# GRU conditioning, latent attention, block memory, and ternary gated feed-forward layer

A Trainium2 kernel in raw Bass, and a series of changes to it. Each change is traced through the code, then its result is given.

The kernel runs as a sequence of blocks in which each engine has its own instruction queue and every cross-engine dependency inside a block is a named counting semaphore. After a short block of input projections comes a GRU over 512 steps, with weight folding and further input projections threaded between the steps. The attention block loops over 4 batches and 16 heads: TensorE projects queries, scores four query tiles into banks 0 to 2, transposes the probabilities and multiplies by the values into bank[6]. VectorE takes row maxima, normalises and rotates queries, ScalarE runs the Exp and most of the PSUM copies, and Pool streams feed-forward weight pieces in and their ternary form out to tern_scratch. Later blocks read a block-wise memory and run the gated feed-forward layer with the ternary weights.

## The inputs

The reference program's inputs, by name, type and shape:

~~~text
x: float32 [4, 512, 512]
cond_2048: float32 [4, 512]
L0_cond_W_ih: float32 [512, 1536]
L0_cond_W_hh: float32 [512, 1536]
L0_cond_b_ih: float32 [1536]
L0_cond_b_hh: float32 [1536]
L0_attn_w_q_a: float32 [512, 384]
L0_attn_q_a_ln: float32 [384]
L0_attn_w_q_b: float32 [384, 3072]
L0_attn_w_kv_a: float32 [512, 192]
L0_attn_kv_a_ln: float32 [128]
L0_attn_w_kv_b: float32 [128, 4096]
L0_attn_w_out: float32 [2048, 512]
L0_cond2_rms_weight: float32 [512]
L0_cond2_Wk: float32 [512, 512]
L0_cond2_Wo: float32 [512, 512]
L0_cond2_ln_gamma: float32 [512]
L0_cond2_ln_beta: float32 [512]
L0_ffn_W_up: float32 [2048, 512]
L0_ffn_W_gate: float32 [2048, 512]
L0_ffn_W_down: float32 [512, 2048]
~~~

## The kernel

This version passes the check below. Parts that the changes do not touch are left out, as marked.

~~~python
from contextlib import ExitStack
import concourse.bass as bass
import numpy as np
from concourse import mybir
F32 = mybir.dt.float32
F32R = mybir.dt.float32r
BF16 = mybir.dt.bfloat16
ACT = mybir.ActivationFunctionType
ALU = mybir.AluOpType
AX_X = mybir.AxisListType.X
P = 128
B, T, D = 4, 512, 512
C = D // P
G3 = 3
NH = 16
QL, KL = 384, 128
DN, DR, DV = 128, 64, 128
QC = QL // P
NT = T // P
F = 2048
FT = F // P
CH = 16
U = 8
BODIES = T // U
NG = 3
TS = P // B
TILES = T // TS
FIRST = 2
GI_BODIES = NG * (TILES - FIRST)
FOLD_BODIES = NH
TW = 4 * F // (B * NH)
NBLK, BLK = 8, T // 8
QSCALE = float(1.0 / np.sqrt(DN + DR))
RMS_EPS = 1e-6
TERN_EPS = 1e-8
KEY0 = [0, 128, 384, 768]
ORDER = [1, 0, 2, 3]
PT0 = [0, 512, 1024, 896]
def build(nc, a):
    x_t, x_rows = a["x_t"], a["x_rows"]
    gi_scratch = nc.dram_tensor("gi_scratch", [TILES, B, TS, NG * 512], F32, kind="Internal").ap()
    gi_tiles = gi_scratch.rearrange("i b s n -> i (b s) n")
    wqk_scratch = nc.dram_tensor("wqk_scratch", [NH, P, QC * P], F32, kind="Internal").ap()
    tern_scratch = nc.dram_tensor("tern_scratch", [3, P, 4 * F], F32, kind="Internal").ap()
    with ExitStack() as ctx:
        def sem(name):
            return ctx.enter_context(nc.semaphore(name))
        def sb(stack, name, shape, dt=F32):
            return stack.enter_context(nc.sbuf_tensor(name, shape, dt))
        bank = [ctx.enter_context(nc.psum_tensor(f"bank{i}", [P, 512], F32)) for i in range(8)]
# ... lines 51 to 64 left out
        with ExitStack() as st:
# ... lines 66 to 77 left out
            with nc.Block() as block:
                @block.sync
                def _(sp):
                    for c in range(C):
                        sp.dma_start(w_ih[:, c], a["w_ih"][:, c]).then_inc(ld_wih, 16)
                        if c == 0:
                            sp.dma_start(xt_first[:], x_t[0:FIRST].rearrange("i p c n -> p i c n")
                                         ).then_inc(ld_first, 16)
                    sp.dma_start(ident[:], a["ident"]).then_inc(ld_const, 16)
                    sp.dma_start(gbias[:], a["b_ih"].to_broadcast([P, NG * 512])).then_inc(ld_bias, 16)
                    sp.dma_start(gbias2[:], a["b_hh"].to_broadcast([P, NG * 512])).then_inc(ld_bias, 16)
                    sp.dma_start(w_hh[:], a["w_hh"]).then_inc(ld_gru, 16)
                    sp.wait_ge(ld_const, 16)
                    for i in range(FIRST):
                        sp.wait_ge(first_added, i + 1)
                        sp.dma_start(gi_tiles[i], gi_first[:, i % 2]).then_inc(first_stored[i % 2], 16)
                    for u in range(2):
                        sp.wait_ge(first_stored[u], 16 * (FIRST // 2))
                @block.gpsimd
                def _(pool):
                    pool.memset(ones[:], 1.0)
                    pool.memset(minus_half[:], -0.5)
                    pool.memset(gates_in[:], 0.0)
                @block.tensor
                def _(pe):
                    pe.wait_ge(ld_wih, 16 * C)
                    pe.wait_ge(ld_first, 16)
                    for i in range(FIRST):
                        if i >= 2:
                            pe.wait_ge(first_added, i - 1)
                        for c in range(C):
                            for n in range(NG):
                                mm = pe.matmul(bank[3 * (i % 2) + n][:], xt_first[:, i, c], w_ih[:, c, n * 512:n * 512 + 512],
                                               start=(c == 0), stop=(c == C - 1))
                        mm.then_inc(first_mm, 1)
                @block.vector
                def _(dve):
                    dve.wait_ge(ld_bias, 32)
                    gb = gbias[:].rearrange("p (j g n) -> p j g n", j=4, g=G3)
                    gb2 = gbias2[:].rearrange("p (j g n) -> p j g n", j=4, g=G3)
                    for g in range(2):
                        dve.tensor_tensor(gb[:, :, g], gb[:, :, g], gb2[:, :, g], ALU.add).then_inc(bias_ready, 1)
                    dve.wait_ge(bias_ready, 2)
                    for i in range(FIRST):
                        dve.wait_ge(first_mm, i + 1)
                        if i >= 2:
                            dve.wait_ge(first_stored[i % 2], 16 * (i // 2))
                        for n in range(NG):
                            add = dve.tensor_tensor(gi_first[:, i % 2, n * 512:n * 512 + 512], bank[3 * (i % 2) + n][:],
                                                    gbias[:, n * 512:n * 512 + 512], ALU.add)
                        add.then_inc(first_added, 1)
        with gru as st:
# ... lines 130 to 146 left out
            HALVES = (slice(0, P // 2), slice(P // 2, P))
# ... lines 148 to 170 left out
            NC = T // CH
            FOLD0 = GI_BODIES
            LAST0 = FOLD0 + FOLD_BODIES
            with nc.Block() as block:
                @block.sync
                def _(sp):
                    sp.dma_start(b_hn[:], a["b_hn"]).then_inc(ld_gru, 16)
                    sp.dma_start(h[:], a["h0"]).then_inc(ld_gru, 16)
                    sp.dma_start(gi_out[:, 0:1], a["zero_col"]).then_inc(gi_stored, 16)
                    sp.dma_start(wqk_out[:, 0:1], a["zero_col"]).then_inc(qk_stored, 16)
                    def load_chunk(k):
                        for j in range(4):
# ... lines 183 to 195 left out
                    def gi_body(i):
                        common(i)
                        sp.wait_ge(gi_added, i + 2)
                        sp.dma_start(gi_tiles[FIRST + i // NG, :, bass.ds((i % NG) * 512, 512)], gi_out[:]
                                     ).then_inc(gi_stored, 16)
                        sp.wait_ge(gi_stored, i * 16 + 32)
# ... lines 202 to 238 left out
                @block.gpsimd
                def _(pool):
                    ring = gates_in[:].rearrange("p k t n -> p (k t) n")
                    pool.wait_ge(ld_gates, 64)
                    for v in range(2):
                        pool.tensor_copy(n_gate[:, v, :], ring[:, v, 2 * P:]).then_inc(n_staged, 1)
                    with pool.Fori(0, T // 2 - 1) as i:
                        for v in range(2):
                            pool.wait_ge(ld_gates, ((i * 2 + v + 2) // CH) * 64 + 64)
                            pool.wait_ge(nin_done, i * 2 + v + 2)
                            pool.tensor_copy(n_gate[:, v, :], ring[:, (i * 2 + v + 2) % (2 * CH), 2 * P:]
                                             ).then_inc(n_staged, 1)
                @block.tensor
                def _(pe):
                    def step(i, v):
# ... lines 254 to 257 left out
                        pe.wait_ge(rh_done, now)
                        pe.matmul(bank_rn[:, 0:P], ident[:], gates[:, 0:P], start=True, stop=False,
                                  skip_group_check=True)
                        pe.matmul(bank_rn[:, P:2 * P], ident[:], b_hn[:], start=False, stop=False,
                                  skip_group_check=True)
                        pe.wait_ge(z_sig, now)
                        pe.matmul(bank_z[:, 0:P], ident[:], gates[:, P:2 * P], start=True, stop=False,
                                  skip_group_check=True)
                        for c in range(C):
                            if c % 2 == 0:
                                pe.wait_ge(ht_done[c // 2], now)
                            for j in range(4):
                                mm = pe.matmul(bank_rn[32 * j:32 * j + B, 0:2 * P], h_t[:, 32 * c:32 * c + B],
                                               w_hh[:, c, j, 0:2 * P], start=False, stop=(c == C - 1),
                                               skip_group_check=True)
                        mm.then_inc(rn_mm, 1)
                        for c in range(C):
                            for j in range(4):
                                mm = pe.matmul(bank_z[32 * j:32 * j + B, 0:P], h_t[:, 32 * c:32 * c + B],
                                               w_hh[:, c, j, 2 * P:], start=False, stop=(c == C - 1),
                                               skip_group_check=True)
                        mm.then_inc(z_mm, 1)
                    pe.wait_ge(ld_gru, 48)
                    with pe.Fori(0, GI_BODIES) as i:
                        for v in range(U):
# ... lines 283 to 286 left out
                            if 2 <= v < 2 + C:
                                c = v - 2
                                mm = pe.matmul(bank_gi[:], xt_in[:, c], w_ih[:, c, bass.ds((i % NG) * 512, 512)],
                                               start=(c == 0), stop=(c == C - 1))
                                if c == C - 1:
                                    mm.then_inc(gi_mm, 1)
                    with pe.Fori(0, FOLD_BODIES) as head:
                        for v in range(U):
                            step(head + FOLD0, v)
                            if v == 2:
                                pe.wait_ge(ld_fold, head * 16 + 16)
                                pe.wait_ge(qk_out, head + 1)
                                for m in range(QC):
                                    mm = pe.matmul(bank_qk[:, m * P:m * P + P], fold_in[:, m * P:m * P + P],
                                                   fold_in[:, QL:QL + KL], start=True, stop=True)
                                mm.then_inc(qk_mm, 1)
                            if v == 3:
                                pe.wait_ge(vo_out, head + 1)
                                pe.matmul(bank_vo[:], fold_in[:, QL + KL:QL + KL + DV], fold_in[:, QL + KL + DV:],
                                          start=True, stop=True).then_inc(vo_mm, 1)
                    with pe.Fori(LAST0, BODIES) as i:
                        for v in range(U):
                            step(i, v)
                @block.scalar
                def _(act):
                    act.wait_ge(ld_gru, 48)
                    act.activation(r[:], b_hn[:], ACT.Sigmoid).then_inc(r_sig, 1)
                    act.activation(z[:], b_hn[:], ACT.Sigmoid).then_inc(z_sig, 1)
                    act.activation(n[:], b_hn[:], ACT.Tanh).then_inc(hist_done, 1)
                    act.wait_ge(r_sig, 1)
                    act.wait_ge(z_sig, 1)
                    act.wait_ge(hist_done, 1)
                    with act.Fori(0, BODIES) as i:
                        for v in range(U):
                            t = i * U + v
                            act.wait_ge(rn_mm, t + 1)
                            act.activation(r[:], bank_rn[:, 0:P], ACT.Sigmoid).then_inc(r_sig, 1)
                            act.wait_ge(z_mm, t + 1)
                            act.activation(z[:], bank_z[:, 0:P], ACT.Sigmoid).then_inc(z_sig, 1)
                            act.wait_ge(nin_done, t + 2)
                            act.activation(n[:], n_in[:], ACT.Tanh).then_inc(n_tanh, 1)
                            act.wait_ge(ht_done[1], t + 2)
                            act.activation(hist[:, :, :, t].rearrange("p b c -> p c b"),
                                           h_t[:].rearrange("p (c q) -> p c q", c=C)[:, :, 0:B],
                                           ACT.Copy).then_inc(hist_done, 1)
                @block.vector
                def _(dve):
                    def step(i, v):
# ... lines 335 to 342 left out
                        dve.wait_ge(n_tanh, t + 1)
                        for q, half in enumerate(HALVES):
                            dve.scalar_tensor_tensor(zn[:, half], z[:, half], 1.0, n[:, half], ALU.subtract,
                                                     ALU.mult).then_inc(zn_done[q], 1)
# ... lines 347 to 355 left out
                        if v == 0:
                            dve.wait_ge(ld_raw, i * 16 + 16)
                            dve.tensor_reduce(abs_part[:, i, :], raw[:], AX_X, ALU.add, apply_absolute_value=True
                                              ).then_inc(abs_done, 1)
                    dve.wait_ge(ld_gru, 48)
# ... lines 361 to 364 left out
                    dve.memset(wvo[:, 0, 0:1], 0.0).then_inc(vo_out, 1)
                    for q, half in enumerate(HALVES):
                        dve.transpose(h_t[:, half], h[:, half]).then_inc(ht_done[q], 1)
                    for stand_in in (nin_done, rh_done, gi_added, qk_out, vo_out):
                        dve.wait_ge(stand_in, 1)
                    with dve.Fori(0, GI_BODIES) as i:
                        for v in range(U):
                            step(i, v)
                            if v == 6:
                                dve.wait_ge(gi_mm, i + 1)
                                dve.wait_ge(gi_stored, i * 16 + 16)
                                dve.tensor_tensor(gi_out[:], bank_gi[:], gbias[:, bass.ds((i % NG) * 512, 512)], ALU.add
                                                  ).then_inc(gi_added, 1)
                    with dve.Fori(0, FOLD_BODIES) as head:
# ... lines 379 to 390 left out
        with ExitStack() as st:
# ... lines 392 to 413 left out
            prob = sb(st, "prob", [P, 10 * P])
            prob_t = sb(st, "prob_t", [P, 10 * P])
            negmax = sb(st, "negmax", [P, NT])
            psum_row = sb(st, "psum_row", [P, NT])
            pinv = sb(st, "pinv", [P, NT])
            o_t = sb(st, "o_t", [P, NH, T])
            raw_piece = sb(st, "raw_piece", [P, 3, TW])
            below = sb(st, "below", [P, 3, TW])
            tern_piece = sb(st, "tern_piece", [P, 3, TW], F32R)
            abs_sum = sb(st, "abs_sum", [P, 3])
            limits = sb(st, "limits", [P, 2, 3])
            ld_att = sem("ld_att")
            ld_head = sem("ld_head")
            ld_rot = sem("ld_rot")
            ld_x1 = sem("ld_x1")
            lat_mm = sem("lat_mm")
            raw_done = sem("raw_done")
            rotk = sem("rotk")
            sq_done = sem("sq_done")
# ... lines 433 to 441 left out
            kvr_mm = sem("kvr_mm")
            kvr_done = sem("kvr_done")
            proj_mm = sem("proj_mm")
            rot_mm = sem("rot_mm")
            qt_done = sem("qt_done")
            qrot_done = sem("qrot_done")
            s_mm = sem("s_mm")
            max_done = sem("max_done")
            exp_done = sem("exp_done")
            inv_done = sem("inv_done")
            norm_done = sem("norm_done")
            tr_mm = sem("tr_mm")
            ptA = sem("ptA")
            ptB = sem("ptB")
            pv_mm = sem("pv_mm")
            o_done = sem("o_done")
            y_mm = sem("y_mm")
            abs_total = sem("abs_total")
            abs_mm = sem("abs_mm")
            limit_step = sem("limit_step")
            ld_piece = sem("ld_piece")
            below_done = sem("below_done")
            tern_done = sem("tern_done")
            tern_stored = sem("tern_stored")
            y_done = sem("y_done")
            def score_out(q):
                return (bank[1][:, 3 * P:], bank[2][:, 0:2 * P], bank[1][:, 0:3 * P], bank[0][:])[q]
            def turn_out(k):
                return (bank[3][:], bank[5][:, 0:3 * P], bank[7][:, 0:2 * P], bank[5][:, 3 * P:])[k]
            with nc.Block() as block:
                @block.sync
                def _(sp):
                    for dst, src in ((w_qa, "w_qa"), (w_kva, "w_kva"), (rope, "rope"), (rope_q, "rope_q"), (dup, "dup"),
                                     (ident_bf, "ident_bf"), (causal, "causal"), (ln_q, "ln_q"), (ln_kv, "ln_kv")):
                        sp.dma_start(dst[:], a[src]).then_inc(ld_att, 16)
                    def load_head(head):
                        sp.dma_start(head_w[:], wqk_scratch[head]).then_inc(ld_head, 16)
                    def load_rot(pair):
                        sp.dma_start(rot_w[:], a["w_rope"][pair]).then_inc(ld_rot, 16)
                    load_head(0)
                    load_rot(0)
                    with sp.Fori(0, B) as b:
                        sp.wait_ge(lat_mm, b * 5 + 5)
                        sp.dma_start(x1[:, b], x_rows[b]).then_inc(ld_x1, 16)
                        with sp.Fori(0, NH // 2) as pair:
                            sp.wait_ge(rot_mm, b * (NH // 2) + pair + 1)
                            load_rot((pair + 1) % (NH // 2))
                            for v in range(2):
                                g = b * NH + pair * 2 + v
                                sp.wait_ge(proj_mm, g + 1)
                                load_head((pair * 2 + v + 1) % NH)
                    sp.wait_ge(ld_head, 16 * (B * NH + 1))
                    sp.wait_ge(ld_rot, 16 * (B * NH // 2 + 1))
                @block.tensor
                def _(pe):
                    def project(g):
                        pe.wait_ge(ld_head, g * 16 + 16)
                        for m in range(QC):
                            mm = pe.matmul(bank[4][:], head_w[:, m * P:m * P + P], q_lat[:, m, :],
                                           start=(m == 0), stop=(m == QC - 1))
                        mm.then_inc(proj_mm, 1)
                    def project_rot(pair):
                        pe.wait_ge(ld_rot, pair * 16 + 16)
                        for m in range(QC):
                            mm = pe.matmul(bank[6][:], rot_w[:, m * P:m * P + P], q_lat[:, m, :],
                                           start=(m == 0), stop=(m == QC - 1))
                        mm.then_inc(rot_mm, 1)
                    def scores(g, v):
                        pe.wait_ge(qt_done, g + 1)
                        pe.wait_ge(qrot_done, g + 2 - v)
                        for q in ORDER:
                            nk = (q + 1) * P
                            out = score_out(q)
                            pe.matmul(out, q_t[:, q * P:q * P + P], kv_t[:, 0:nk],
                                      start=True, stop=False, skip_group_check=True)
                            pe.matmul(out[:, q * P:nk], ident_bf[:], causal[:], start=False, stop=False,
                                      skip_group_check=True)
                            mm = pe.matmul(out, q_rot[:, v, q * P:q * P + P], k_rot[:, 0:nk],
                                           start=False, stop=True, skip_group_check=True)
                            if q != 0:
                                mm.then_inc(s_mm, 2 if q == 2 else 1)
                    def turn(g):
                        for i, q in enumerate(ORDER):
                            pe.wait_ge(norm_done, g * NT + i + 1)
                            for k in range(q + 1):
                                tr = pe.transpose(turn_out(k)[:, (q - k) * P:(q - k + 1) * P],
                                                  prob[:, KEY0[q] + k * P:KEY0[q] + k * P + P], ident[:])
                        tr.then_inc(tr_mm, 1)
                    def values(g):
                        pe.wait_ge(ptA, g * 2 + 1)
                        for i, k in enumerate((0, 1, 3, 2)):
                            if i == 1:
                                pe.wait_ge(ptB, g + 1)
                            if i == 3:
                                pe.wait_ge(ptA, g * 2 + 2)
                            mm = pe.matmul(bank[6][:, k * P:], kv_rows[:, k, :], prob_t[:, PT0[k]:PT0[k] + (NT - k) * P],
                                           start=(i == 0), stop=(i == NT - 1), skip_group_check=True)
                        mm.then_inc(pv_mm, 1)
                    pe.wait_ge(abs_total, 1)
                    pe.matmul(bank[7][:, 0:3], ones[:], abs_sum[:], start=True, stop=True).then_inc(abs_mm, 1)
                    pe.wait_ge(ld_att, 16 * 9)
                    pe.wait_ge(limit_step, 1)
                    with pe.Fori(0, B) as b:
                        for m in range(QC):
                            for c in range(C):
                                mm = pe.matmul(bank[m][:], w_qa[:, c, m * P:m * P + P], hist[:, b, c, :],
# ... lines 548 to 554 left out
                        pe.wait_ge(sq_done, b * 4 + 4)
                        for i, ms in enumerate((range(QC), range(QC, QC + 1))):
                            for q in range(NT):
                                for m in ms:
# ... lines 559 to 561 left out
                        pe.wait_ge(rotk, b + 1)
                        pe.matmul(bank[4][:], dup[:], k_rot[:], start=True, stop=True).then_inc(kdup_mm, 1)
                        for i in range(2):
                            pe.wait_ge(diag_done, b * 2 + i + 1)
                            pe.matmul(bank[6 + i][:], ones[:], rms_diag[:, i, :], start=True, stop=True
                                      ).then_inc(spread_mm, 1)
                        pe.wait_ge(lat_done, b * 4 + 4)
                        for k in range(NT):
                            tr = pe.transpose(bank[3][:, k * P:k * P + P], kv_t[:, k * P:k * P + P], ident[:])
                        tr.then_inc(kvr_mm, 1)
                        pe.wait_ge(krot_done, b + 1)
                        project(b * NH)
                        project_rot(b * (NH // 2))
                        pe.wait_ge(kvr_done, b + 1)
                        scores(b * NH, 0)
                        with pe.Fori(0, NH // 2 - 1) as pair:
                            for v in range(2):
                                g = b * NH + pair * 2 + v
                                project(g + 1)
                                if v == 1:
                                    pe.wait_ge(o_done, g)
                                    project_rot(b * (NH // 2) + pair + 1)
                                turn(g)
                                scores(g + 1, (v + 1) % 2)
                                values(g)
                        g = b * NH + NH - 2
                        project(g + 1)
                        turn(g)
                        scores(g + 1, 1)
                        values(g)
                        turn(g + 1)
# ... lines 593 to 597 left out
                                               start=(hd == 0), stop=(hd == NH - 1))
                            mm.then_inc(y_mm, 1)
                        pe.wait_ge(y_done, b * NT + NT)
                @block.gpsimd
                def _(pool):
                    def load_piece(i):
                        pool.dma_start(raw_piece[:], a["ffn"][:, :, bass.ds(i * TW, TW)].rearrange("w p n -> p w n")
                                       ).then_inc(ld_piece, 16)
                    load_piece(0)
                    pool.dma_start(below[:, 0, 0:1], a["zero_col"]).then_inc(tern_stored, 16)
                    with pool.Fori(0, B) as b:
                        pool.wait_ge(rms_a, b * 2 + 2)
                        flat = rms[:].rearrange("p i q -> p (i q)")
                        pool.tensor_tensor(flat, flat, minus_half[:, 0:1].to_broadcast([P, 2 * NT]), ALU.pow
                                           ).then_inc(rms_b, 1)
                        with pool.Fori(0, NH) as hd:
                            g = b * NH + hd
                            pool.wait_ge(tern_done, g + 1)
                            pool.dma_start(tern_scratch[:, :, bass.ds(g * TW, TW)].rearrange("w p n -> p w n"),
                                           tern_piece[:].bitcast(F32)).then_inc(tern_stored, 16)
                            load_piece((g + 1) % (B * NH))
                    pool.wait_ge(ld_piece, 16 * (B * NH + 1))
                    pool.wait_ge(tern_stored, 16 * (B * NH + 1))
                @block.scalar
                def _(act):
                    def head(g):
                        for i, q in enumerate(ORDER):
                            nk = (q + 1) * P
                            act.wait_ge(max_done, g * NT + (3 if q == 0 else i + 1))
                            act.activation(prob[:, KEY0[q]:KEY0[q] + nk], score_out(q), ACT.Exp,
                                           bias=negmax[:, q:q + 1], scale=1.0,
                                           accum_out=psum_row[:, q:q + 1]).then_inc(exp_done, 1)
                    def copy_q(g):
                        act.wait_ge(proj_mm, g + 1)
                        act.activation(q_t[:], bank[4][:], ACT.Copy).then_inc(qt_done, 1)
                    def turned(g):
                        act.wait_ge(tr_mm, g + 1)
                        for k in (0, 2):
                            act.activation(prob_t[:, PT0[k]:PT0[k] + (NT - k) * P], turn_out(k), ACT.Copy
                                           ).then_inc(ptA, 1)
                    def keep_o(g, hd):
                        act.wait_ge(pv_mm, g + 1)
                        act.activation(o_t[:, hd, :], bank[6][:], ACT.Copy).then_inc(o_done, 1)
                    with act.Fori(0, B) as b:
                        for m in range(QC):
                            act.wait_ge(raw_done, b * 4 + m + 1)
                            act.activation(sq[:, m, :], q_raw[:, m, :], ACT.Square).then_inc(sq_done, 1)
                        act.wait_ge(raw_done, b * 4 + 4)
                        act.activation(sq[:, QC, :], kv_raw[:], ACT.Square).then_inc(sq_done, 1)
                        act.wait_ge(kdup_mm, b + 1)
                        act.activation(k_rot[:], bank[4][:], ACT.Copy).then_inc(krot_done, 1)
                        act.wait_ge(kvr_mm, b + 1)
                        act.activation(kv_rows[:].rearrange("p k n -> p (k n)"), bank[3][:], ACT.Copy
                                       ).then_inc(kvr_done, 1)
                        copy_q(b * NH)
                        head(b * NH)
                        with act.Fori(0, NH - 1) as hd:
                            g = b * NH + hd
                            copy_q(g + 1)
                            turned(g)
                            head(g + 1)
                            keep_o(g, hd)
                        g = b * NH + NH - 1
                        turned(g)
                        keep_o(g, NH - 1)
                @block.vector
                def _(dve):
                    def head(g):
                        def normalise(i):
                            q = ORDER[i]
                            nk = (q + 1) * P
                            dve.wait_ge(exp_done, g * NT + i + 1)
                            dve.reciprocal(pinv[:, q:q + 1], psum_row[:, q:q + 1]).then_inc(inv_done, 1)
                            dve.wait_ge(inv_done, g * NT + i + 1)
                            dve.tensor_scalar(prob[:, KEY0[q]:KEY0[q] + nk], prob[:, KEY0[q]:KEY0[q] + nk],
                                              pinv[:, q:q + 1], None, ALU.mult).then_inc(norm_done, 1)
                        for i, q in enumerate(ORDER):
                            dve.wait_ge(s_mm, g * NT + i + 1)
                            dve.tensor_reduce(negmax[:, q:q + 1], score_out(q), AX_X, ALU.max,
                                              negate=True).then_inc(max_done, 1)
                            if i > 1:
                                normalise(i - 2)
                        normalise(NT - 2)
                        normalise(NT - 1)
                    def turned(g):
                        dve.wait_ge(tr_mm, g + 1)
                        dve.tensor_copy(prob_t[:, PT0[1]:PT0[1] + NT * P], bank[5][:]).then_inc(ptB, 1)
                    def rotate_q(pair):
                        dve.wait_ge(rot_mm, pair + 1)
                        for v in range(2):
                            rows = slice(v * DR, v * DR + DR)
                            for i in range(2):
                                mul = dve.tensor_tensor(q_rot[i * DR:i * DR + DR, v, :], bank[6][rows, :],
                                                        rope_q[rows, i, :], ALU.mult)
                            mul.then_inc(qrot_done, 1)
                    def ternary(g):
                        dve.wait_ge(ld_piece, g * 16 + 16)
                        for w in range(3):
                            ins = dve.tensor_scalar(below[:, w, :], raw_piece[:, w, :], limits[:, 1, w:w + 1], None,
                                                    ALU.is_lt)
                        ins.then_inc(below_done, 1)
                        dve.wait_ge(below_done, g + 1)
                        dve.wait_ge(tern_stored, g * 16 + 16)
                        for w in range(3):
                            ins = dve.scalar_tensor_tensor(tern_piece[:, w, :], raw_piece[:, w, :], limits[:, 0, w:w + 1],
                                                           below[:, w, :], ALU.is_gt, ALU.subtract)
                        ins.then_inc(tern_done, 1)
                    dve.tensor_reduce(abs_sum[:], abs_part[:].rearrange("p i w -> p w i"), AX_X, ALU.add
                                      ).then_inc(abs_total, 1)
                    dve.wait_ge(abs_mm, 1)
                    dve.tensor_scalar(w_scale[:], bank[7][:, 0:3], 1.0 / (D * F), TERN_EPS, ALU.mult, ALU.add
                                      ).then_inc(limit_step, 1)
                    dve.wait_ge(limit_step, 1)
                    dve.wait_ge(tern_stored, 16)
                    for i, factor in enumerate((0.5, -0.5)):
                        dve.tensor_scalar(limits[:, i, :], w_scale[:], factor, None, ALU.mult).then_inc(limit_step, 1)
                    dve.wait_ge(limit_step, 3)
                    dve.wait_ge(ld_att, 16 * 9)
                    dve.tensor_scalar(ln_q[:], ln_q[:], QSCALE, None, ALU.mult).then_inc(lnq_scaled, 1)
                    dve.wait_ge(lnq_scaled, 1)
                    with dve.Fori(0, B) as b:
                        for m in range(QC):
                            dve.wait_ge(lat_mm, b * 5 + m + 1)
# ... lines 721 to 724 left out
                        dve.tensor_tensor(k_rot[:], bank[4][:], rope[:], ALU.mult).then_inc(rotk, 1)
                        for i, width in enumerate((QL, KL)):
                            dve.wait_ge(ss_mm, b * 2 + i + 1)
                            dve.tensor_scalar(rms[:, i], bank[5 + i][:, 0:NT], 1.0 / width, RMS_EPS, ALU.mult, ALU.add
# ... lines 729 to 766 left out
        NB = B * NBLK
        with ExitStack() as st:
# ... lines 769 to 791 left out
            with nc.Block() as block:
                @block.sync
                def _(sp):
                    for dst, src in ((wk_t[:], a["wk_t"]), (wo_t[:], a["wo_t"]), (block_sel[:], a["block_sel"]),
                                     (batch_mask[:], a["batch_mask"]), (batch_row[:], a["batch_row"]),
                                     (key_w[:], a["key_w"].to_broadcast([NB, D])),
                                     (query[:], a["query"].to_broadcast([NB, D])),
                                     (gamma_t[:], a["gamma_t"]), (beta_t[:], a["beta_t"])):
                        sp.dma_start(dst, src).then_inc(ld_c2, 16)
                    for i in range(4):
                        for w in range(2):
                            sp.dma_start(tern[w][:].bitcast(F32).rearrange("p (c e) -> p c e", c=C)[:, :, i * 512:i * 512 + 512],
                                         tern_scratch[w].rearrange("p (c e) -> p c e", c=C)[:, :, i * 512:i * 512 + 512]
                                         ).then_inc(ld_tern[i], 16)
                        sp.dma_start(tern[2][:, i * F:(i + 1) * F].bitcast(F32), tern_scratch[2][:, i * F:(i + 1) * F]
                                     ).then_inc(ld_tern[i], 16)
                @block.tensor
                def _(pe):
                    pe.wait_ge(ld_c2, 16 * 9)
                    for b in range(B):
                        for q in range(NT):
                            for c in range(C):
                                at = c * NB + b * NBLK + 2 * q
                                mm = pe.matmul(bank[0][:, at:at + 2], x1[:, b, q, c * P:c * P + P], block_sel[:],
                                               start=True, stop=True)
                    mm.then_inc(pe_step, 1)
                    pe.wait_ge(dve_step, 1)
                    for c in range(C):
                        pe.matmul(bank[1][0:NB, :], blocks_t[:, c, :], wk_t[:, c, :], start=(c == 0), stop=(c == C - 1))
                    for c in range(C):
                        mm = pe.transpose(bank[2][0:NB, c * P:c * P + P], blocks_t[:, c, :], ident[:])
                    mm.then_inc(pe_step, 1)
                    pe.wait_ge(dve_step, 7)
                    pe.transpose(bank[3][0:1, 0:NB], stat[:, 3:4], ident[0:NB, 0:NB]).then_inc(pe_step, 1)
                    pe.wait_ge(dve_step, 12)
                    pe.matmul(bank[4][0:NB, 0:1], row[0:1, 2, :], ones[0:1, 0:1], start=True, stop=True
                              ).then_inc(pe_step, 1)
                    pe.wait_ge(dve_step, 13)
                    for c in range(C):
                        mm = pe.matmul(bank[5][:, c * B:c * B + B], blocks[:, c * P:c * P + P], pick[:],
                                       start=True, stop=True)
                    mm.then_inc(pe_step, 1)
                    pe.wait_ge(dve_step, 14)
                    for c in range(C):
                        mm = pe.matmul(bank[6][0:B, :], mix_t[:, c * B:c * B + B], wo_t[:, c, :],
                                       start=(c == 0), stop=(c == C - 1))
                    mm.then_inc(pe_step, 1)
                    pe.wait_ge(dve_step, 15)
                    for b in range(B):
                        mm = pe.matmul(bank[b][:], batch_row[:, b * P:b * P + P], proj[:], start=True, stop=True)
                    mm.then_inc(pe_step, 1)
                @block.gpsimd
                def _(pool):
                    pool.wait_ge(dve_step, 6)
                    pool.tensor_tensor(stat[:, 2:3], stat[:, 2:3], minus_half[0:NB, :], ALU.pow).then_inc(pool_step, 1)
                @block.scalar
                def _(act):
                    act.wait_ge(dve_step, 2)
                    act.activation(junk[:], keys[:], ACT.Square, accum_out=stat[:, 0:1]).then_inc(act_step, 1)
                    act.wait_ge(dve_step, 9)
                    act.activation(row[0:1, 1, :], row[0:1, 0, :], ACT.Exp).then_inc(act_step, 1)
# ... lines 853 to 891 left out
        with ExitStack() as st:
# ... lines 893 to 900 left out
            LN_STEPS = 4 * NT + 1
            LN_AT = [FT - 3 - 3 * (NT - q) for q in range(NT)]
# ... lines 903 to 924 left out
            with nc.Block() as block:
                @block.sync
                def _(sp):
                    sp.dma_start(y_out[:, 0, 0:1], a["zero_col"]).then_inc(y_stored, 16)
                    with sp.Fori(0, B) as g:
                        sp.wait_ge(y_scaled, g * NT + NT + 1)
                        sp.dma_start(out_rows[g], y_out[:]).then_inc(y_stored, 16)
                    sp.wait_ge(y_stored, 16 * B + 16)
                @block.tensor
                def _(pe):
                    def expand(g, e):
# ... lines 936 to 938 left out
                        for w, out in ((up_w, up), (gate_w, gate)):
                            for c in range(C):
                                if e == 0 and w is up_w:
                                    pe.wait_ge(x_split, g * 2 * C + 2 * c + 2)
                                for half, part in enumerate((x_hi, x_lo)):
                                    mm = pe.matmul(out[:], w[:, c, e * P:e * P + P], part[:, c, :],
                                                   start=(c == 0 and half == 0), stop=(c == C - 1 and half == 1))
# ... lines 946 to 971 left out
                def _(act):
                    with act.Fori(0, B) as g:
                        for c in range(C):
                            act.wait_ge(xn_t, g * C + c + 1)
                            if c >= 2:
                                act.wait_ge(x_split, g * 2 * C + 2 * (c - 1))
                            act.activation(xg[:, c % 2, :], bank[4 + c][:], ACT.Identity, bias=beta_t[:, c:c + 1],
                                           scale=gamma_t[:, c:c + 1]).then_inc(xg_done, 1)
                        for e in range(FT):
                            act.wait_ge(up_mm, g * FT + e + 1)
                            if e >= 2:
                                act.wait_ge(hid_done, g * FT + e)
                            act.activation(act_up[:, e % 2, :], bank[4 + 2 * (e % 2)][:], ACT.Silu,
                                           scale=w_scale[:, 0:1]).then_inc(silu_done, 1)
                            act.wait_ge(hid_done, g * FT + e + 2)
                            if e >= 2:
                                act.wait_ge(down_mm, g * FT + e - 1)
                            act.activation(h_hi[:, e % 2, :], hid[:, e % 2, :], ACT.Copy).then_inc(hhi_done, 1)
                @block.vector
                def _(dve):
# ... lines 992 to 1003 left out
                    def ask_rstd():
                        dve.tensor_scalar(rstd[:], mv[:, :, 1], RMS_EPS, None, ALU.add).then_inc(ln_step, 1)
                    def normalise(g):
                        dve.wait_ge(rstd_done, g + 1)
                        for q in range(NT):
                            dve.tensor_scalar(xn[:, q, :], xn[:, q, :], mv[:, q, 0:1], rstd[:, q:q + 1], ALU.subtract,
                                              ALU.mult).then_inc(ln_step, 1)
# ... lines 1011 to 1041 left out
                @block.gpsimd
                def _(pool):
                    with pool.Fori(0, B + 1) as g:
                        pool.wait_ge(ln_step, g * LN_STEPS + 3 * NT + 1)
                        pool.tensor_tensor(rstd[:], rstd[:], minus_half[:, 0:1].to_broadcast([P, NT]), ALU.pow
                                           ).then_inc(rstd_done, 1)
# ... lines 1048 to 1066 left out
def kernel(x, cond_2048, L0_cond_W_ih, L0_cond_W_hh, L0_cond_b_ih, L0_cond_b_hh, L0_attn_w_q_a, L0_attn_q_a_ln,
# ... lines 1068 to 1072 left out
    def np32(v):
        return np.ascontiguousarray(np.asarray(v))
    def tiles(w):
        return w.reshape(-1, P, w.shape[-1]).transpose(1, 0, 2)
# ... lines 1077 to 1122 left out
    aps = {k: nc.dram_tensor(f"in_{k}", v.shape, mybir.dt.from_np(v.dtype), kind="ExternalInput").ap()
           for k, v in arrays.items()}
    aps["out"] = nc.dram_tensor("out_0", [B, T, D], F32, kind="ExternalOutput").ap()
# ... lines 1126 to 1129 left out
~~~

## The check

Each version is built for the chip and then run in the instruction-level simulator with its race detector on. The run must end, and the outputs must be finite and agree with the reference within bounds. A version can fail by a data race (a PSUM bank conflict among them), a semaphore race, a deadlock, NaN or inf, wrong values, a read of memory that it has not written, or a refusal by the build. The simulator fills memory that was never written with NaN and refuses most reads of bytes that still belong to an earlier tile.

## Change 1, to the kernel above

~~~diff
--- before.py
+++ after.py
@@ -420,6 +420,7 @@
             raw_piece = sb(st, "raw_piece", [P, 3, TW])
             below = sb(st, "below", [P, 3, TW])
             tern_piece = sb(st, "tern_piece", [P, 3, TW], F32R)
+            spare = sb(st, "spare", [P, 1])
             abs_sum = sb(st, "abs_sum", [P, 3])
             limits = sb(st, "limits", [P, 2, 3])
             ld_att = sem("ld_att")
@@ -463,6 +464,7 @@
             below_done = sem("below_done")
             tern_done = sem("tern_done")
             tern_stored = sem("tern_stored")
+            tern_free = sem("tern_free")
             y_done = sem("y_done")
             def score_out(q):
                 return (bank[1][:, 3 * P:], bank[2][:, 0:2 * P], bank[1][:, 0:3 * P], bank[0][:])[q]
@@ -508,7 +510,7 @@
                         mm.then_inc(rot_mm, 1)
                     def scores(g, v):
                         pe.wait_ge(qt_done, g + 1)
-                        pe.wait_ge(qrot_done, g + 2 - v)
+                        pe.wait_ge(qrot_done, g + 1)
                         for q in ORDER:
                             nk = (q + 1) * P
                             out = score_out(q)
@@ -604,7 +606,7 @@
                         pool.dma_start(raw_piece[:], a["ffn"][:, :, bass.ds(i * TW, TW)].rearrange("w p n -> p w n")
                                        ).then_inc(ld_piece, 16)
                     load_piece(0)
-                    pool.dma_start(below[:, 0, 0:1], a["zero_col"]).then_inc(tern_stored, 16)
+                    pool.memset(below[:], 0.0).then_inc(tern_free, 1)
                     with pool.Fori(0, B) as b:
                         pool.wait_ge(rms_a, b * 2 + 2)
                         flat = rms[:].rearrange("p i q -> p (i q)")
@@ -616,14 +618,15 @@
                             pool.dma_start(tern_scratch[:, :, bass.ds(g * TW, TW)].rearrange("w p n -> p w n"),
                                            tern_piece[:].bitcast(F32)).then_inc(tern_stored, 16)
                             load_piece((g + 1) % (B * NH))
+                            pool.wait_ge(tern_stored, g * 16 + 16)
+                            pool.memset(spare[:], 0.0).then_inc(tern_free, 1)
                     pool.wait_ge(ld_piece, 16 * (B * NH + 1))
-                    pool.wait_ge(tern_stored, 16 * (B * NH + 1))
                 @block.scalar
                 def _(act):
                     def head(g):
                         for i, q in enumerate(ORDER):
                             nk = (q + 1) * P
-                            act.wait_ge(max_done, g * NT + (3 if q == 0 else i + 1))
+                            act.wait_ge(max_done, g * NT + i + 1)
                             act.activation(prob[:, KEY0[q]:KEY0[q] + nk], score_out(q), ACT.Exp,
                                            bias=negmax[:, q:q + 1], scale=1.0,
                                            accum_out=psum_row[:, q:q + 1]).then_inc(exp_done, 1)
@@ -675,9 +678,8 @@
                             dve.wait_ge(s_mm, g * NT + i + 1)
                             dve.tensor_reduce(negmax[:, q:q + 1], score_out(q), AX_X, ALU.max,
                                               negate=True).then_inc(max_done, 1)
-                            if i > 1:
-                                normalise(i - 2)
-                        normalise(NT - 2)
+                            if i > 0:
+                                normalise(i - 1)
                         normalise(NT - 1)
                     def turned(g):
                         dve.wait_ge(tr_mm, g + 1)
@@ -697,7 +699,7 @@
                                                     ALU.is_lt)
                         ins.then_inc(below_done, 1)
                         dve.wait_ge(below_done, g + 1)
-                        dve.wait_ge(tern_stored, g * 16 + 16)
+                        dve.wait_ge(tern_free, g + 1)
                         for w in range(3):
                             ins = dve.scalar_tensor_tensor(tern_piece[:, w, :], raw_piece[:, w, :], limits[:, 0, w:w + 1],
                                                            below[:, w, :], ALU.is_gt, ALU.subtract)
@@ -708,7 +710,7 @@
                     dve.tensor_scalar(w_scale[:], bank[7][:, 0:3], 1.0 / (D * F), TERN_EPS, ALU.mult, ALU.add
                                       ).then_inc(limit_step, 1)
                     dve.wait_ge(limit_step, 1)
-                    dve.wait_ge(tern_stored, 16)
+                    dve.wait_ge(tern_free, 1)
                     for i, factor in enumerate((0.5, -0.5)):
                         dve.tensor_scalar(limits[:, i, :], w_scale[:], factor, None, ALU.mult).then_inc(limit_step, 1)
                     dve.wait_ge(limit_step, 3)
~~~

The change gates ternary's writes of tern_piece on a new Pool-driven tern_free, loosens the qrot_done wait in scores and the max_done wait in ScalarE's head, and runs normalise one query tile behind. Two things are to be checked: whether ScalarE's Exp for q == 0 and VectorE's tensor_reduce for q == 2 never access bank[1] together, and whether rotate_q finishes reading bank[6] before values overwrites it.

`score_out` puts q == 0 in `bank[1][:, 3 * P:]` and q == 2 in `bank[1][:, 0:3 * P]`: one bank, all 128 partitions. VectorE's reduction for q == 0 brings max_done to 4g + 2, `normalise(0)` awaits exp_done 4g + 1, the Exp of q == 1, and then the reduction for q == 2 reads bank[1]. ScalarE's Exp for q == 0 now waits on `g * NT + i + 1`, which is 4g + 2. Its own increment is first awaited by `normalise(1)`, behind the q == 2 reduction. So neither read waits for the other, and the Trainium skill's page "PSUM — Partial Sum Buffer" counts two reads in one bank and quadrant as a collision.

`rotate_q(1)` raises qrot_done to 3 after v == 0 and to 4 after v == 1, both reading bank[6]. `scores(2, 0)` now passes at 3, and the first matmul of `values(1)` waits only on ptA before it overwrites bank[6]: a second race. It stands behind `turn(1)`, which needs head 1's norm_done, so the bank[1] pair of head 0 is met first.

Verdict: it fails with a data race.

Result: the version failed with a data race.

~~~text
PsumBankConflict: PSUM bank conflict (core 0): DVE READ(bank1) and the earlier Activation READ(bank1) both use PSUM bank 1, partitions 0-31, and nothing orders them: the earlier instruction is Activation instruction #2060 and engine DVE is only synchronized with Activation instructions through #2059. Two engines may not access one 2048-byte PSUM bank within the same 32-partition quadrant at the same time, reads included and whether or not their bytes overlap (here partitions 0-127 on Activation and 0-127 on DVE): the bank is one single-ported RAM per partition and the hardware does not arbitrate. On trn2 the NEFF runs to completion and NRT reports TRAINIUM_NC_ERROR_TYPE_PSUM_COLLISION (NRT_EXEC_COMPLETED_WITH_ERR, code 1004), a colliding read can return corrupted data and a colliding Activation or DVE write is mostly dropped; measured for every pairing of a PE write, an Activation read or write and a DVE read or write in one block, clean across quadrants and across banks. Order the two with a semaphore wait, or put them on different banks. (neuron-cc's scheduler fences such pairs, in a pass concourse does not run; Tile serializes the accesses to each PSUM bank.)
[cut]
~~~

## Change 2, to the kernel above

~~~diff
--- before.py
+++ after.py
@@ -675,9 +675,8 @@
                             dve.wait_ge(s_mm, g * NT + i + 1)
                             dve.tensor_reduce(negmax[:, q:q + 1], score_out(q), AX_X, ALU.max,
                                               negate=True).then_inc(max_done, 1)
-                            if i > 1:
-                                normalise(i - 2)
-                        normalise(NT - 2)
+                            if i > 0:
+                                normalise(i - 1)
                         normalise(NT - 1)
                     def turned(g):
                         dve.wait_ge(tr_mm, g + 1)
~~~

The change makes VectorE's head normalise each query tile one iteration after its maximum instead of two. Two things are to be checked: whether the exp_done count that normalise(i - 1) awaits can be reached with only the max_done increments issued by then, and whether normalise still runs once for every index in order, so that inv_done and norm_done keep their counts.

With `ORDER = [1, 0, 2, 3]`, the reduction of trip i brings max_done to 4g + i + 1. `normalise(0)` runs in trip 1 and awaits exp_done 4g + 1; that Exp needs max_done 4g + 1, issued in trip 0. `normalise(1)` runs in trip 2 and awaits 4g + 2; the Exp for q == 0 needs max_done 4g + 3, which trip 2's own reduction issues ahead of the call. `normalise(2)` in trip 3 needs an Exp gated at 4g + 3, and the call after the loop needs one gated at 4g + 4. Each wait is met by increments already queued.

The calls are `normalise(i - 1)` for i = 1, 2, 3 and then `normalise(NT - 1)`: indices 0, 1, 2, 3, once each. inv_done and norm_done rise by four per head, in the order in which `turn` waits on `g * NT + i + 1`.

The Exp for q == 0 still waits for the q == 2 reduction, a head's last VectorE read of bank[1], and normalise touches SBUF only, so no score bank is shared in time.

Verdict: it passes the check.

Result: the version passed the check.

## Change 3, to the kernel above

~~~diff
--- before.py
+++ after.py
@@ -478,8 +478,13 @@
                         sp.dma_start(head_w[:], wqk_scratch[head]).then_inc(ld_head, 16)
                     def load_rot(pair):
                         sp.dma_start(rot_w[:], a["w_rope"][pair]).then_inc(ld_rot, 16)
+                    def load_piece(i):
+                        sp.dma_start(raw_piece[:], a["ffn"][:, :, bass.ds(i * TW, TW)].rearrange("w p n -> p w n")
+                                     ).then_inc(ld_piece, 16)
                     load_head(0)
                     load_rot(0)
+                    load_piece(0)
+                    sp.dma_start(below[:, 0, 0:1], a["zero_col"]).then_inc(tern_stored, 16)
                     with sp.Fori(0, B) as b:
                         sp.wait_ge(lat_mm, b * 5 + 5)
                         sp.dma_start(x1[:, b], x_rows[b]).then_inc(ld_x1, 16)
@@ -490,8 +495,14 @@
                                 g = b * NH + pair * 2 + v
                                 sp.wait_ge(proj_mm, g + 1)
                                 load_head((pair * 2 + v + 1) % NH)
+                                sp.wait_ge(tern_done, g + 1)
+                                sp.dma_start(tern_scratch[:, :, bass.ds(g * TW, TW)].rearrange("w p n -> p w n"),
+                                             tern_piece[:].bitcast(F32)).then_inc(tern_stored, 16)
+                                load_piece((g + 1) % (B * NH))
                     sp.wait_ge(ld_head, 16 * (B * NH + 1))
                     sp.wait_ge(ld_rot, 16 * (B * NH // 2 + 1))
+                    sp.wait_ge(ld_piece, 16 * (B * NH + 1))
+                    sp.wait_ge(tern_stored, 16 * (B * NH + 1))
                 @block.tensor
                 def _(pe):
                     def project(g):
@@ -528,14 +539,13 @@
                                                   prob[:, KEY0[q] + k * P:KEY0[q] + k * P + P], ident[:])
                         tr.then_inc(tr_mm, 1)
                     def values(g):
-                        pe.wait_ge(ptA, g * 2 + 1)
-                        for i, k in enumerate((0, 1, 3, 2)):
-                            if i == 1:
-                                pe.wait_ge(ptB, g + 1)
-                            if i == 3:
-                                pe.wait_ge(ptA, g * 2 + 2)
+                        for k in range(NT):
+                            if k % 2 == 0:
+                                pe.wait_ge(ptA, g * 2 + k // 2 + 1)
+                            else:
+                                pe.wait_ge(ptB, g * 2 + k // 2 + 1)
                             mm = pe.matmul(bank[6][:, k * P:], kv_rows[:, k, :], prob_t[:, PT0[k]:PT0[k] + (NT - k) * P],
-                                           start=(i == 0), stop=(i == NT - 1), skip_group_check=True)
+                                           start=(k == 0), stop=(k == NT - 1), skip_group_check=True)
                         mm.then_inc(pv_mm, 1)
                     pe.wait_ge(abs_total, 1)
                     pe.matmul(bank[7][:, 0:3], ones[:], abs_sum[:], start=True, stop=True).then_inc(abs_mm, 1)
@@ -572,8 +582,6 @@
                         pe.wait_ge(krot_done, b + 1)
                         project(b * NH)
                         project_rot(b * (NH // 2))
-                        pe.wait_ge(kvr_done, b + 1)
-                        scores(b * NH, 0)
                         with pe.Fori(0, NH // 2 - 1) as pair:
                             for v in range(2):
                                 g = b * NH + pair * 2 + v
~~~

The change adds the piece loads and ternary stores to the sync queue, reorders values with new ptB thresholds, and drops the kvr_done wait and scores(b * NH, 0). Two things are to be checked: whether raw_piece and tern_scratch transfers are issued by one queue only, keeping ld_piece and tern_stored counts true, and whether s_mm still receives the increments that head(b * NH) awaits.

Pool's block is untouched: it still calls `load_piece(0)`, copies `a["zero_col"]` into below, and in each of 64 trips stores tern_piece and loads raw_piece. Sync now issues the same transfers. Ahead of its `load_piece(0)` stand only other loads and no wait; Pool's call opens its queue, also without a wait. Both write all of raw_piece, and the Trainium skill's page "DMA: Bandwidth & Descriptors" leaves only a waited completion semaphore to order two transfers. This pair is a race. The two copy the same columns, yet together they bring ld_piece to 32, the count that `ternary(1)` takes as proof of piece 1.

For s_mm, the remaining calls begin at `scores(g + 1, (v + 1) % 2)` with g = b * NH. VectorE's head 0 awaits s_mm 1; `turn(0)` awaits norm_done 1, which needs that head's maximum and Exp; `scores(1, 1)` stands behind `turn(0)`. That circle is a deadlock, and k == 3 in values would starve too, awaiting ptB 2g + 2 against one increment per head. The unwaited raw_piece loads open the block, so their race is met first.

Verdict: it fails with a data race.

Result: the version failed with a data race.

~~~text
RaceCondition: Single-core race (core 0)
WRITE(raw_piece) without proper synchronization with prior op WRITE(raw_piece) that updates ld_piece to 16, but this WRITE only waited on ld_piece >= 0. Both are SDMA packets (numbered per (queue, engine) ring, over the whole run, in the order their producers registered them): prior is packets on SWDGE queue 0 (qPoolDynamic) engines 0,1,2,3,4,5,6,7,8,9,10,11,12,13,14,15 (#0 on engine 0); current is packets on HWDGE queue of SP (qSPDynamicHW) engines 0,1,2,3,4,5,6,7,8,9,10,11,12,13,14,15 (#308 on engine 0): different DMA queues, and nothing but a waited semaphore orders packets across queues. R [cut]
[cut]
~~~
